# A change to a kernel

A Trainium2 kernel in raw Bass. Each change is traced through the code before it is run; then its result is given, and at the end why.

## The inputs

From the reference program:

~~~python
kernel_name = 'mk_adj_ffn_d1_adj_r2_3f86c5'
~~~

The reference program's inputs, by name, type and shape:

~~~text
x: float32 [8, 2048, 128]
adj: float32 [2048, 2048]
L0_gnn_W: float32 [128, 128]
L0_ffn_W_in: float32 [128, 644]
L0_ffn_conv_w: float32 [384, 4]
L0_ffn_conv_b: float32 [384]
L0_ffn_dt_bias: float32 [4]
L0_ffn_A_log: float32 [4]
L0_ffn_D: float32 [4]
L0_ffn_norm_w: float32 [256]
L0_ffn_W_out: float32 [256, 128]
L0_ffn_W_lin: float32 [128, 128]
L0_ffn_b_lin: float32 [128]
~~~

## The kernel

This version passes the check below. Parts that the changes do not touch are left out, as marked.

~~~python
import concourse.bass as bass
from concourse import mybir
from contextlib import ExitStack
F32 = mybir.dt.float32
F16 = mybir.dt.float16
BF16 = mybir.dt.bfloat16
ACT = mybir.ActivationFunctionType
ALU = mybir.AluOpType
P = 128
B, N, F = 8, 2048, 128
KT = N // P
GC = 4
GT = GC * P
NQ = N // GT
G_ALL = B * NQ
H, HD, DS = 4, 64, 64
DI = H * HD
TAPS = 4
EPS = 1e-5
L_SCALE = 4096.0
X_SCALE = 1024.0
MASKED = -1e30
ATANH = [2.0000000078777487, 0.6666631593508168, 0.4002485372344133, 0.2796141883517147, 0.2817465726146668]
DT_OPS = 10
def over(ap, axis, n):
    a = ap.unsqueeze(axis)
    shape = list(a.shape)
    shape[axis] = n
    return a.to_broadcast(shape)
def gnn_mamba(nc, x, adj, gnn_W, W_in, conv_w, conv_b, dt_bias, A_log, D, norm_w, W_out, W_lin, b_lin, out):
    with ExitStack() as ctx:
        def sb(name, shape, dt=F32):
            return ctx.enter_context(nc.sbuf_tensor(name, shape, dt))
        def sem(name):
            return ctx.enter_context(nc.semaphore(name))
        lap = sb("lap", [P, KT * N])
        S_ = lap[:, :].rearrange("p (k n) -> p k n", k=KT)
        L_ = lap[:, :].bitcast(F16).rearrange("p (k q t n) -> p k q t n", k=KT, q=NQ, t=2)
        lnx = sb("lnx", [P, KT, 2, F], F16)
        xhat = sb("xhat", [P, KT, F])
        gT_xn = sb("gT_xn", [P, GT])
        x1 = sb("x1", [P, NQ, GC, F])
        xnT = sb("xnT", [P, GT])
# ... lines 44 to 46 left out
        xs = sb("xs", [P, 2, 3, GT])
        sz = sb("sz", [P, 2, 2, GT])
        CC = sb("CC", [P, GT])
        Lx = sb("Lx", [P, 2, H, P])
        CE = sb("CE", [P, 2, 2, P])
# ... lines 52 to 59 left out
        ident = sb("ident", [P, P])
# ... lines 61 to 71 left out
        aexp = sb("aexp", [P, H])
        aneg = sb("aneg", [P, H])
        blin = sb("blin", [P, F])
        half = sb("half", [P, 16])
        mone = sb("mone", [P, 16])
        st1 = sb("st1", [P, GC, 6])
        mv1 = sb("mv1", [P, GC, 2])
        rs1 = sb("rs1", [P, GC])
# ... lines 80 to 93 left out
        dce = sb("dce", [P, 2, 2])
        ssm = sb("ssm", [P, GC])
        rms = sb("rms", [P, GC])
        diag = sz[:, 0, :, :].rearrange("p a b -> p (a b)")[:, 0:GT].rearrange("p (t n) -> p t n", t=GC)
        ring = xs[:, :, :, :].rearrange("p a j n -> p (a j) n")
        RING = 6
        ones = sz[:, 1, 0, 0:P]
        rsp = xnT[:, 0:KT * NQ].rearrange("p (k q) -> p k q", k=KT)
        rsum, cinv, negc, msk = (xnT[:, KT * (NQ + i):KT * (NQ + i + 1)] for i in range(4))
        wo = Lx[:, 0, 0:2, :]
        woT = Lx[:, 1, 0:2, :]
        wl = Lx[:, 0, 2, :]
        bank = [ctx.enter_context(nc.psum_tensor(f"bank{i}", [P, 512], F32)) for i in range(8)]
        p_gn, p_front, p_ip, p_diff, p_e, p_y = bank[0], bank[1], bank[2], bank[3], bank[4], bank[5]
        p_tg = [bank[6], bank[7]]
        p_cumT = p_front[0:48, 64:128].bitcast(BF16)
        adj_in = [sem(f"adj_in{i}") for i in range(KT)]
        w_landed = sem("w_landed")
        consts_pool = sem("consts_pool")
# ... lines 113 to 115 left out
        aexp_done, aneg_done = sem("aexp_done"), sem("aneg_done")
        wot_mm, wot_done, wc_mm, wc_done = sem("wot_mm"), sem("wot_done"), sem("wc_mm"), sem("wc_done")
        sym_mm, sym_add = sem("sym_mm"), sem("sym_add")
        relu_done, rsum_done, cinv_done = sem("relu_done"), sem("rsum_done"), sem("cinv_done")
        diag_done, cbc_mm = sem("diag_done"), sem("cbc_mm")
        lt_done, ld_done, lhi_done = sem("lt_done"), sem("ld_done"), sem("lhi_done")
        llo_dve, llo_pool = sem("llo_dve"), sem("llo_pool")
        xh_in = [sem("xh_in0"), sem("xh_in1")]
        st1_done, mv1_done, rs1_done, xh_done = sem("st1_done"), sem("mv1_done"), sem("rs1_done"), sem("xh_done")
        hi_done, lo_done = sem("hi_done"), sem("lo_done")
# ... lines 126 to 145 left out
        def wait(eng, s, value):
            if isinstance(value, int) and value <= 0:
                return
            eng.wait_ge(s, value)
        def wait_apart(eng, s, value):
            wait(eng, s, value)
            if not isinstance(value, int):
                eng.sem_inc(unread, 1)
        def every_step(eng, step):
            for q in range(NQ):
                step(0, q, True, q >= 1, q >= 2, q >= 3)
            with eng.Fori(1, B - 1) as b:
                for q in range(NQ):
                    step(b, q, True, True, True, True)
            for q in range(NQ):
                step(B - 1, q, True, True, True, True)
            for q in range(3):
                step(B, q, False, q < 1, q < 2, True)
        sym_items = []
# ... lines 165 to 167 left out
                sym_items += [(j, i0, n, True), (j, i0, n, False)]
            sym_items.append((j, j, 1, True))
        sym_after = {j: max(m for m, it in enumerate(sym_items) if it[0] == j) + 1 for j in range(KT)}
        relu_items = [(k, q) for last in range(3, KT, 4) for k in range(last + 1) for q in range(NQ)
                      if max(k, 4 * q + 3) <= last and max(k, 4 * q + 3) > last - 4]
        l_items = [(k, q) for q in range(NQ) for k in range(KT)]
        def on_pool(m):
            return m % 3 == 2
        def x_tiles(t, b, q):
            return t[b, q * GT:(q + 1) * GT, :].rearrange("(t p) f -> p t f", p=P)
        def b_and_q(b, q, back):
            return (b, q - back) if q >= back else (b - 1, q - back + NQ)
        def of_parity(b, q, back):
            return 2 * b + (q - back) // 2 + 1
        block = ctx.enter_context(nc.Block())
        @block.sync
        def _(sp):
# ... lines 185 to 200 left out
                                      D.rearrange("(j h) -> h j", h=2)[hh].partition_broadcast(HD)))
                    for dst, src in small:
                        sp.dma_start(dst, src, allow_slow_non_contiguous=True).then_inc(w_landed, 16)
            for q in range(NQ):
                if q >= 2:
                    sp.wait_ge(xh_in[q % 2], 16)
                sp.dma_start(xhat[:, q * GC:(q + 1) * GC, :], x_tiles(x, 0, q)).then_inc(xh_in[q % 2], 16)
            def step(b, q, gn, ap, bk, tl):
                s = b * NQ + q
                if gn:
                    wait(sp, stored[q % 2], 16 * of_parity(b, q, 4))
                    sp.dma_start(x1[:, q, :, :], x_tiles(x, b, q)).then_inc(x_in[q % 2], 16)
                    if not isinstance(b, int) or b < B - 1:
                        sp.wait_ge(lo_done, 4 * b + 4)
                        sp.wait_ge(hi_done, 4 * b + 4)
                        sp.dma_start(xhat[:, q * GC:(q + 1) * GC, :],
                                     x_tiles(x, b + 1, q)).then_inc(xh_in[q % 2], 16)
                if tl:
                    bt, qt = b_and_q(b, q, 3)
                    sp.wait_ge(out_done, s - 2)
                    sp.dma_start(x_tiles(out, bt, qt), x1[:, qt, :, :]).then_inc(stored[qt % 2], 16)
                if ap:
                    g, pr = s - 1, (q - 1) % 2
                    wait_apart(sp, silu_done, 5 * g + 1)
                    wait(sp, ce_done, 4 * g)
                    wait(sp, g_mm, 4 * g)
                    for hh in range(2):
                        sp.dma_start(CC[hh * DS:(hh + 1) * DS, :], xs[DS:2 * DS, pr, 2, :]).then_inc(cc_in, 16)
# ... lines 229 to 232 left out
        def _(pool):
# ... lines 234 to 236 left out
            g_.memset(maskb[:, :], 0.0)
            g_.memset(pick[:, :, :], 0.0)
            g_.memset(half[:, :], -0.5)
            g_.memset(mone[:, :], -1.0)
            g_.memset(zero3[:, :], 0.0)
            g_.memset(onec[:, :], 1.0 / DI)
            g_.memset(ones, 1.0).then_inc(zeroed, 1)
# ... lines 244 to 257 left out
            def rstd1(n):
                wait_apart(pool, mv1_done, n + 1)
                wait_apart(pool, xh_done, n)
                g_.tensor_scalar(rs1[:, :], mv1[:, :, 1], EPS, None, ALU.add).then_inc(rs1_var, 1)
                pool.wait_ge(rs1_var, n + 1)
                g_.tensor_tensor(rs1[:, :], rs1[:, :], half[:, 0:GC], ALU.pow).then_inc(rs1_done, 1)
# ... lines 264 to 271 left out
            g_.tensor_tensor(cinv[:, :], cinv[:, :], msk[:, :], ALU.mult).then_inc(cinv_done, 1)
            pool.wait_ge(cinv_done, 4)
            g_.tensor_scalar(negc[:, :], cinv[:, :], -L_SCALE, None, ALU.mult).then_inc(cinv_done, 1)
            for m, (k, q) in enumerate(l_items):
                if on_pool(m):
                    pool.wait_ge(lhi_done, m + 1)
                    g_.tensor_tensor(L_[:, k, q, 1, :], ring[:, m % RING, :], L_[:, k, q, 0, :],
                                     ALU.subtract).then_inc(llo_pool, 1)
            def chunk_decay_and_ce(h, c):
                cb = c % 2
                pool.wait_ge(e_exp, 4 * h + c + 1)
                wait_apart(pool, yst_done, 4 * h + c - 1)
                g_.tensor_copy(dce[:, cb, :], CE[:, cb, :, P - 1]).then_inc(dce_done, 1)
                if c == 0:
                    pool.wait_ge(cc_in, 32 * h + 32)
                pool.wait_ge(dce_done, 4 * h + c + 1)
                g_.tensor_tensor(CE[:, cb, :, :], CE[:, cb, :, :],
                                 over(CC[:, c * P:(c + 1) * P], 1, 2), ALU.mult).then_inc(ce_done, 1)
            def chunk_xdd(h, c):
                cb = c % 2
                pool.wait_ge(xdt_done, 4 * h + c + 1)
                pool.wait_ge(dcy_done, 4 * h + c + 1)
                wait(pool, mid_mm, 4 * h + c - 1)
                g_.tensor_tensor(xdd[:, cb, :, :, :].rearrange("p h j d -> p j h d"),
                                 xdtp[:, cb, :, 0:HD].rearrange("p (j h) d -> p j h d", h=2),
                                 over(dcy[:, cb, :].rearrange("p (j h) -> p j h", h=2), 3, HD),
                                 ALU.mult).then_inc(xdd_done, 1)
            def split_cum(g, pr):
                pool.wait_ge(ncum_done, g + 1)
                wait_apart(pool, parts_mm, g)
                nc_ = ncum[:, pr, :]
                g_.tensor_copy(parts[:, 0, :], nc_).then_inc(split, 1)
                pool.wait_ge(split, 3 * g + 1)
                g_.tensor_tensor(res[:, :], nc_, parts[:, 0, :], ALU.subtract).then_inc(split, 1)
                wait_apart(pool, split, 3 * g + 2)
                g_.tensor_copy(parts[:, 1, :], res[:, :]).then_inc(split, 1)
                pool.wait_ge(split, 3 * g + 3)
                g_.tensor_tensor(parts[:, 2, :], res[:, :], parts[:, 1, :], ALU.subtract).then_inc(parts_done, 1)
            def step(b, q, gn, ap, bk, tl):
                s = b * NQ + q
                g, h, t = s - 1, s - 2, s - 3
                pa, pb = (q - 1) % 2, q % 2
                last = isinstance(b, int) and b >= B - 1
                if bk:
                    chunk_decay_and_ce(h, 0)
                if tl:
                    pool.wait_ge(ss_done, t + 1)
# ... lines 319 to 324 left out
                    g_.tensor_tensor(rs2[:, :], rs2[:, :], half[:, 0:GC], ALU.pow).then_inc(rs2_done, 1)
                if bk:
                    chunk_xdd(h, 0)
                if bk:
                    chunk_decay_and_ce(h, 1)
                    chunk_xdd(h, 1)
                if ap:
                    qa = (q - 1) % 4
                    pool.wait_ge(xn_done, g + 1)
                    g_.tensor_tensor(x1[:, qa, :, :], x1[:, qa, :, :], over(blin[:, :], 1, GC),
                                     ALU.add).then_inc(xb_done, 1)
                if gn and not last:
                    rstd1(s + NQ)
                if bk:
                    chunk_decay_and_ce(h, 2)
                    chunk_xdd(h, 2)
                if ap:
                    split_cum(g, pa)
                if bk:
                    chunk_decay_and_ce(h, 3)
# ... lines 345 to 353 left out
        def _(act):
            a_ = nc.scalar
            act.wait_ge(w_landed, 16 * 12)
            a_.activation(aexp[:, :], aexp[:, :], ACT.Exp).then_inc(aexp_done, 1)
            act.wait_ge(wot_mm, 1)
            a_.activation(woT, p_front[:, 0:2 * P].rearrange("p (j c) -> p j c", j=2), ACT.Copy).then_inc(wot_done, 1)
            done = 0
            for k, q in relu_items:
                need = sym_after[max(k, 4 * q + 3)]
                if need > done:
                    act.wait_ge(sym_add, need)
                    done = need
                blk = S_[:, k, q * GT:(q + 1) * GT]
                a_.activation(blk, blk, ACT.Relu, accum_out=rsp[:, k, q:q + 1]).then_inc(relu_done, 1)
            def split_hi(kk, count):
                act.wait_ge(xh_done, count)
                a_.activation(lnx[:, 4 * kk:4 * kk + 4, 0, :], xhat[:, 4 * kk:4 * kk + 4, :],
                              ACT.Copy, scale=X_SCALE).then_inc(hi_done, 1)
            for kk in range(4):
                split_hi(kk, kk + 1)
            for m, (k, q) in enumerate(l_items):
                act.wait_ge(lt_done, m + 1)
                if k // 4 == q:
                    act.wait_ge(ld_done, k + 1)
                a_.activation(L_[:, k, q, 0, :], ring[:, m % RING, :], ACT.Copy).then_inc(lhi_done, 1)
            def exps(h, c, pr):
                cb = c % 2
                wait(act, mid_mm, 4 * h + c - 1)
                act.wait_ge(e_mm, 4 * h + c + 1)
                a_.activation(CE[:, cb, :, :], p_e[:, 0:2 * P].rearrange("p (j l) -> p j l", j=2),
                              ACT.Exp).then_inc(e_exp, 1)
                act.wait_ge(diff_mm, 4 * h + c + 1)
                act.wait_ge(ncum_done, h + 1)
                for hh in range(H):
                    last = a_.activation(Lx[:, cb, hh, :], p_diff[:, hh * P:(hh + 1) * P], ACT.Exp,
                                         bias=ncum[:, pr, c * H + hh:c * H + hh + 1])
                last.then_inc(l_exp, 1)
            def conv_in(g, i, j, pr, first):
                n = 3 * g + i
                buf = (pr + i) % 2
                act.wait_ge(ip_mm, 5 * g + i + 1)
                wait(act, conv_done, n - 1)
                if i == 0:
                    wait(act, ss_mm, g - 1)
                    wait(act, out_mm, g - 1)
                wait(act, ip_free, 3 * (g - 1) + i + 1)
                a_.activation(xraw[:, buf, 0:3], zero3[:, 0:3] if first else halo[:, 1 - pr, j, :], ACT.Copy)
                a_.activation(xraw[:, buf, 3:3 + GT], p_ip[:, :], ACT.Copy)
                a_.activation(halo[:, pr, j, :], p_ip[:, GT - 3:GT], ACT.Copy)
                a_.activation(xs[:, pr, j, :], p_ip[:, :], ACT.Identity, bias=cb_[:, j:j + 1],
                              scale=cw[:, j, 3:4]).then_inc(ip_free, 1)
            def step(b, q, gn, ap, bk, tl):
                s = b * NQ + q
                g, h, t = s - 1, s - 2, s - 3
                pa, pb = (q - 1) % 2, q % 2
                last = isinstance(b, int) and b >= B - 1
                hi = gn and q == NQ - 1 and not last
                if bk:
                    exps(h, 1, pb)
                if ap:
                    act.wait_ge(t_mm, g + 1)
                    wait(act, ip_mm, 5 * g)
                    a_.activation(xnT[:, :], p_front[:, :], ACT.Copy).then_inc(xnT_done, 1)
                if bk:
                    exps(h, 2, pb)
                if ap:
                    act.wait_ge(nab_done, g + 1)
                    a_.activation(e_dt[:, :], nab[:, :], ACT.Exp).then_inc(e_done, 1)
                    conv_in(g, 0, 2, pa, (q - 1) % 4 == 0)
                if hi:
                    act.wait_ge(gn_mm, 4 * s + 1)
                    split_hi(0, 4 * (b + 1) + 1)
                if ap:
                    conv_in(g, 1, 0, pa, (q - 1) % 4 == 0)
                if bk:
                    exps(h, 3, pb)
                if ap:
                    act.wait_ge(cum_mm, g + 1)
                    a_.activation(ncum[:, pa, :], p_front[:, 32:48], ACT.Copy, scale=-1.0).then_inc(ncum_done, 1)
                    conv_in(g, 2, 1, pa, (q - 1) % 4 == 0)
# ... lines 434 to 457 left out
                    wait(act, t_mm, s)
                    a_.activation(gT_xn[:, :], p_gn[:, :], ACT.Copy,
                                  scale=1.0 / (L_SCALE * X_SCALE)).then_inc(gT_done, 1)
                if hi:
                    split_hi(3, 4 * (b + 1) + 4)
                if ap:
                    exps(g, 0, pa)
            every_step(act, step)
        @block.vector
        def _(dve):
            v_ = nc.vector
            v_.memset(dce[:, :, :], 0.0)
            for m, (j, i0, n, row) in enumerate(sym_items):
                dve.wait_ge(sym_mm, m + (2 if row and j != i0 else 1))
                dst = S_[:, j, i0 * P:(i0 + n) * P].rearrange("p (i n) -> p i n", i=n) if row \
                    else S_[:, i0:i0 + n, j * P:(j + 1) * P]
                v_.tensor_tensor(dst, dst, bank[m % 8][:, 0:n * P].rearrange("p (i n) -> p i n", i=n),
                                 ALU.add).then_inc(sym_add, 1)
                if m == 12:
                    dve.wait_ge(aexp_done, 1)
                    v_.tensor_scalar(aneg[:, :], aexp[:, :], -1.0, None, ALU.mult).then_inc(aneg_done, 1)
            def norm1(n, q, cs=range(GC)):
                dve.wait_ge(rs1_done, n + 1)
                for c in cs:
                    xt = xhat[:, q * GC + c, :]
                    last = v_.tensor_scalar(xt, xt, mv1[:, c, 0:1], rs1[:, c:c + 1], ALU.subtract, ALU.mult)
                if c == GC - 1:
                    last.then_inc(xh_done, 1)
            def stats1(n, q, nth, cs=range(GC)):
                dve.wait_ge(xh_in[q % 2], 16 * nth)
                for c in cs:
                    last = v_.bn_stats(st1[:, c, :], xhat[:, q * GC + c, :])
                if c == GC - 1:
                    last.then_inc(st1_done, 1)
            def aggr1(n):
                dve.wait_ge(st1_done, n + 1)
                wait_apart(dve, xh_done, n)
                for c in range(GC):
                    last = v_.bn_aggr(mv1[:, c, :], st1[:, c, :])
                last.then_inc(mv1_done, 1)
            def split_lo(kk, count):
                dve.wait_ge(hi_done, count)
                v_.scalar_tensor_tensor(lnx[:, 4 * kk:4 * kk + 4, 1, :], xhat[:, 4 * kk:4 * kk + 4, :], X_SCALE,
                                        lnx[:, 4 * kk:4 * kk + 4, 0, :], ALU.mult, ALU.subtract).then_inc(lo_done, 1)
            for q in range(NQ):
                stats1(q, q, q // 2 + 1)
                aggr1(q)
                norm1(q, q)
                split_lo(q, q + 1)
            dve.wait_ge(wc_mm, 1)
            for j in range(2):
                last = v_.tensor_scalar(wc[:, j, :], p_e[:, j * P:(j + 1) * P], nwc[:, j:j + 1], None, ALU.mult)
            last.then_inc(wc_done, 1)
            dve.wait_ge(relu_done, KT * NQ)
            v_.tensor_reduce(out=rsum[:, :], in_=rsp[:, :, :], axis=mybir.AxisListType.X,
                             op=ALU.add).then_inc(rsum_done, 1)
            dve.wait_ge(cinv_done, 5)
            for q in range(NQ):
                wait(dve, cbc_mm, q)
                v_.tensor_tensor(diag, over(ident[:, :], 1, GC), over(cinv[:, q * GC:(q + 1) * GC], 2, P),
                                 ALU.mult).then_inc(diag_done, 1)
            lo_mine = 0
            def lap_lo(m):
                k, q = l_items[m]
                dve.wait_ge(lhi_done, m + 1)
                v_.tensor_tensor(L_[:, k, q, 1, :], ring[:, m % RING, :], L_[:, k, q, 0, :],
                                 ALU.subtract).then_inc(llo_dve, 1)
            LAG = 3
            for m, (k, q) in enumerate(l_items):
                if m >= RING:
                    if on_pool(m - RING):
                        dve.wait_ge(llo_pool, sum(on_pool(i) for i in range(m - RING + 1)))
                    else:
                        dve.wait_ge(llo_dve, sum(not on_pool(i) for i in range(m - RING + 1)))
                if k == 0:
                    dve.wait_ge(cbc_mm, q + 1)
                v_.scalar_tensor_tensor(ring[:, m % RING, :], S_[:, k, q * GT:(q + 1) * GT], negc[:, k:k + 1],
                                        bank[q][:, :], ALU.mult, ALU.mult).then_inc(lt_done, 1)
                if k // 4 == q:
                    dve.wait_ge(lt_done, m + 1)
                    dg = ring[:, m % RING, (k % 4) * P:(k % 4 + 1) * P]
                    v_.scalar_tensor_tensor(dg, ident[:, :], L_SCALE, dg, ALU.mult, ALU.add).then_inc(ld_done, 1)
                if m >= LAG and not on_pool(m - LAG):
                    lap_lo(m - LAG)
            for m in range(len(l_items) - LAG, len(l_items)):
                if not on_pool(m):
                    lap_lo(m)
            def pre(h, c, pr, first):
                cb = c % 2
                tg = p_tg[cb]
                if first and c == 0:
                    wait(dve, yst_done, 4 * h)
                    v_.memset(state[:, 0, :, :], 0.0)
                dve.wait_ge(g_mm, 4 * h + c + 1)
                wait(dve, mid_mm, 4 * h + c - 1)
                wait(dve, xdd_done, 4 * h + c - 1)
                dve.wait_ge(l_exp, 4 * h + c + 1)
                v_.tensor_copy(dcy[:, cb, :], Lx[:, cb, :, P - 1]).then_inc(dcy_done, 1)
                v_.tensor_tensor(xdtp[:, cb, :, 0:HD], tg[:, 0:DI].rearrange("p (h d) -> p h d", h=H),
                                 over(dtv[:, pr, c * H:(c + 1) * H], 2, HD), ALU.mult).then_inc(xdt_done, 1)
                v_.tensor_copy(Bp[:, cb, DS:2 * DS], tg[:, DI:DI + DS])
                dve.wait_ge(dcy_done, 4 * h + c + 1)
                v_.tensor_tensor(Lx[:, cb, :, :], over(tg[:, 320:448], 1, H), Lx[:, cb, :, :],
                                 ALU.mult).then_inc(m_done, 1)
            def post_state(h, c, js=range(2)):
                cb = c % 2
                dve.wait_ge(mid_mm, 4 * h + c + 1)
                for j in js:
                    for hh in range(2):
                        rows = slice(hh * DS, (hh + 1) * DS)
                        v_.scalar_tensor_tensor(
                            state[rows, 1 - cb, j, hh * HD:(hh + 1) * HD], state[rows, cb, j, hh * HD:(hh + 1) * HD],
                            dce[rows, cb, j:j + 1], p_y[rows, 2 * P + j * HD:2 * P + (j + 1) * HD], ALU.mult, ALU.add)
            def post_y(h, c, pr):
                for j in range(2):
                    xc = xs[:, pr, j, c * P:(c + 1) * P]
                    last = v_.scalar_tensor_tensor(xc, xc, dcol[:, j:j + 1], p_y[:, j * P:(j + 1) * P],
                                                   ALU.mult, ALU.add)
                last.then_inc(yst_done, 1)
# ... lines 577 to 603 left out
            def conv_tap(g, i, j, k, pr):
                buf = (pr + i) % 2
                if k == 2:
                    dve.wait_ge(ip_free, 3 * g + i + 1)
                else:
                    dve.wait_ge(tap, 6 * g + 2 * i + 2 - k)
                acc = xs[:, pr, j, :]
                v_.scalar_tensor_tensor(acc, xraw[:, buf, k:k + GT], cw[:, j, k:k + 1], acc,
                                        ALU.mult, ALU.add).then_inc(tap if k else conv_done, 1)
            def step(b, q, gn, ap, bk, tl):
# ... lines 614 to 618 left out
                last = isinstance(b, int) and b >= B - 1
                ln1 = gn and not last
                nth = 2 * (b + 1) + q // 2 + 1
                if ap:
                    dve.wait_ge(w_mm, g + 1)
                    dve.wait_ge(x_in[pa], 16 * of_parity(b, q, 1))
                    xt = x1[:, qa, :, :]
# ... lines 626 to 640 left out
                    ins.then_inc(mv2_done, 1)
                if bk:
                    pre(h, 0, pb, first)
                if ap:
                    dve.wait_ge(rs2_done, g + 1)
                    for c in range(GC):
                        ins = v_.tensor_scalar(gT_xn[:, c * P:(c + 1) * P], x1[:, qa, c, :], mv2[:, c, 0:1],
# ... lines 648 to 659 left out
                    pre(h, 1, pb, first)
                    post_state(h, 0)
                    post_y(h, 0, pb)
                if ap:
                    dve.wait_ge(dt_mm, g + 1)
                    wait(dve, dA_done, g)
                    v_.tensor_tensor(v_dt[:, :].rearrange("p (c h) -> p c h", h=H),
# ... lines 667 to 672 left out
                    v_.scalar_tensor_tensor(nab[:, :], v_dt[:, :], -1.0, v_dt[:, :], ALU.mult, ALU.min).then_inc(nab_done, 1)
                if bk:
                    pre(h, 2, pb, first)
                if ap:
                    link(g, 0, pa)
                if ln1:
                    stats1(s + NQ, q, nth, [1])
# ... lines 680 to 711 left out
                    conv_tap(g, 1, 0, 2, pa)
                if bk:
                    pre(h, 3, pb, first)
                if ap:
                    conv_tap(g, 1, 0, 1, pa)
                if bk:
                    post_state(h, 2)
# ... lines 719 to 741 left out
        def _(pe):
# ... lines 743 to 762 left out
            pe.wait_ge(wc_done, 1)
            for q in range(NQ):
                pe.wait_ge(diag_done, q + 1)
                t_.matmul(bank[q][:, :], ones, diag.rearrange("p t n -> p (t n)"), start=True,
                          stop=True).then_inc(cbc_mm, 1)
            pe.wait_ge(llo_dve, sum(not on_pool(m) for m in range(len(l_items))))
            pe.wait_ge(llo_pool, sum(on_pool(m) for m in range(len(l_items))))
            def laplacian(b, q, m0, m1):
                s = b * NQ + q
                for m in range(m0, m1):
                    k, term = m // 3, m % 3
                    if m == 0:
                        wait(pe, gT_done, s)
                    if q == 0 and m % 12 == 0:
                        pe.wait_ge(lo_done, 4 * b + m // 12 + 1)
                        pe.wait_ge(hi_done, 4 * b + m // 12 + 1)
                    ins = t_.matmul(p_gn[:, :], lnx[:, k, term // 2, :], L_[:, k, q, term % 2, :],
                                    start=(m == 0), stop=(m == 3 * KT - 1))
                    if m % 12 == 11:
                        ins.then_inc(gn_mm, 1)
            def chunk_in(h, c, pr):
                cb = c % 2
                tg = p_tg[cb]
                cs = slice(c * P, (c + 1) * P)
                rows = cumT[:, pr, :]
                pe.wait_ge(cumT_done, h + 1)
                wait(pe, e_exp, 4 * h + c)
                for j in range(2):
                    ins = t_.matmul(p_e[:, j * P:(j + 1) * P], pick[:, c * H + 2 * j:c * H + 2 * j + 2, :].rearrange("r h d -> r (h d)"),
                                    rows, start=True, stop=True)
                ins.then_inc(e_mm, 1)
                wait(pe, l_exp, 4 * h + c)
                t_.matmul(p_diff[:, :], identb[:, :], over(maskb[:, :], 1, H), start=True, stop=False)
                for hh in range(H):
                    ins = t_.matmul(p_diff[:, hh * P:(hh + 1) * P], over(pick[:, c * H + hh, 0], 1, P), rows,
                                    start=False, stop=(hh == H - 1))
                ins.then_inc(diff_mm, 1)
                if c == 0:
                    pe.wait_ge(silu_done, 5 * h + 3)
                    pe.wait_ge(cc_in, 32 * h + 32)
                wait(pe, m_done, 4 * h + c - 1)
                t_.transpose(tg[:, 0:P], xs[:, pr, 0, cs], ident[:, :])
                t_.transpose(tg[:, P:2 * P], xs[:, pr, 1, cs], ident[:, :])
                t_.transpose(tg[:, DI:DI + DS], xs[0:DS, pr, 2, cs], ident[0:DS, 0:DS])
                t_.matmul(tg[:, 320:448], xs[0:DS, pr, 2, cs], CC[0:DS, cs], start=True, stop=True).then_inc(g_mm, 1)
# ... lines 808 to 826 left out
            def project(g, i):
                col = (DI + 2 * P, DI, DI + P, 0, P)[i]
                if i in (1, 2, 3):
                    pe.wait_ge(ip_free, 3 * g + i)
                else:
                    wait(pe, silu_done, 5 * g + i)
                if i == 0:
                    wait(pe, out_done, g - 1)
                t_.matmul(p_ip[:, :], w_in[:, col:col + P], xnT[:, :], start=True, stop=True).then_inc(ip_mm, 1)
            def step(b, q, gn, ap, bk, tl):
# ... lines 837 to 911 left out
                    project(g, 4)
                if gn:
                    laplacian(b, q, 38, 48)
                if ap:
                    chunk_in(g, 0, pa)
            every_step(pe, step)
_INS = ["x", "adj", "L0_gnn_W", "L0_ffn_W_in", "L0_ffn_conv_w", "L0_ffn_conv_b", "L0_ffn_dt_bias", "L0_ffn_A_log",
        "L0_ffn_D", "L0_ffn_norm_w", "L0_ffn_W_out", "L0_ffn_W_lin", "L0_ffn_b_lin"]
def kernel(**inputs):
# ... lines 921 to 926 left out
    for name in _INS:
        a = _np.ascontiguousarray(inputs[name])
        arrays[f"in_{name}"] = a
        args.append(nc.dram_tensor(f"in_{name}", a.shape, _mybir.dt.from_np(a.dtype), kind="ExternalInput").ap())
    o = nc.dram_tensor("out", (B, N, F), F32, kind="ExternalOutput").ap()
# ... lines 932 to 935 left out
~~~

## The check

Each version is built for the chip and then run in the instruction-level simulator with its race detector on. The run must end, and the outputs must be finite and agree with the reference within bounds. A version can fail by a data race, a semaphore race, a deadlock, NaN or inf, wrong values, a read of memory that it has not written, or a refusal by the build. The simulator fills memory that was never written with NaN and refuses most reads of bytes that still belong to an earlier tile.

## Change 1, to the kernel above

~~~diff
--- before.py
+++ after.py
@@ -73,7 +73,7 @@
         aneg = sb("aneg", [P, H])
         blin = sb("blin", [P, F])
         half = sb("half", [P, 16])
-        mone = sb("mone", [P, 16])
+        negc = sb("negc", [P, KT])
         st1 = sb("st1", [P, GC, 6])
         mv1 = sb("mv1", [P, GC, 2])
         rs1 = sb("rs1", [P, GC])
@@ -94,18 +94,21 @@
         dce = sb("dce", [P, 2, 2])
         ssm = sb("ssm", [P, GC])
         rms = sb("rms", [P, GC])
-        diag = sz[:, 0, :, :].rearrange("p a b -> p (a b)")[:, 0:GT].rearrange("p (t n) -> p t n", t=GC)
-        ring = xs[:, :, :, :].rearrange("p a j n -> p (a j) n")
-        RING = 6
-        ones = sz[:, 1, 0, 0:P]
+        diag = sz[:, 0, :, :].rearrange("p a (t n) -> p a t n", t=GC)
+        ring = [xs[:, 1, 0, :], xs[:, 1, 1, :], xs[:, 1, 2, :], sz[:, 1, 0, :], sz[:, 1, 1, :],
+                Lx[:, 1, :, :].rearrange("p h l -> p (h l)")]
+        RING = len(ring)
+        LAG = 3
+        ones = xs[:, 0, 0, 0:P]
         rsp = xnT[:, 0:KT * NQ].rearrange("p (k q) -> p k q", k=KT)
-        rsum, cinv, negc, msk = (xnT[:, KT * (NQ + i):KT * (NQ + i + 1)] for i in range(4))
+        rsum, cinv, msk = (xnT[:, KT * (NQ + i):KT * (NQ + i + 1)] for i in range(3))
         wo = Lx[:, 0, 0:2, :]
         woT = Lx[:, 1, 0:2, :]
         wl = Lx[:, 0, 2, :]
         bank = [ctx.enter_context(nc.psum_tensor(f"bank{i}", [P, 512], F32)) for i in range(8)]
         p_gn, p_front, p_ip, p_diff, p_e, p_y = bank[0], bank[1], bank[2], bank[3], bank[4], bank[5]
         p_tg = [bank[6], bank[7]]
+        p_col = [p_e, p_y, p_tg[0], p_tg[1]]
         p_cumT = p_front[0:48, 64:128].bitcast(BF16)
         adj_in = [sem(f"adj_in{i}") for i in range(KT)]
         w_landed = sem("w_landed")
@@ -116,7 +119,7 @@
         aexp_done, aneg_done = sem("aexp_done"), sem("aneg_done")
         wot_mm, wot_done, wc_mm, wc_done = sem("wot_mm"), sem("wot_done"), sem("wc_mm"), sem("wc_done")
         sym_mm, sym_add = sem("sym_mm"), sem("sym_add")
-        relu_done, rsum_done, cinv_done = sem("relu_done"), sem("rsum_done"), sem("cinv_done")
+        relu_act, relu_dve, rsum_done, cinv_done = sem("relu_act"), sem("relu_dve"), sem("rsum_done"), sem("cinv_done")
         diag_done, cbc_mm = sem("diag_done"), sem("cbc_mm")
         lt_done, ld_done, lhi_done = sem("lt_done"), sem("ld_done"), sem("lhi_done")
         llo_dve, llo_pool = sem("llo_dve"), sem("llo_pool")
@@ -168,11 +171,20 @@
                 sym_items += [(j, i0, n, True), (j, i0, n, False)]
             sym_items.append((j, j, 1, True))
         sym_after = {j: max(m for m, it in enumerate(sym_items) if it[0] == j) + 1 for j in range(KT)}
-        relu_items = [(k, q) for last in range(3, KT, 4) for k in range(last + 1) for q in range(NQ)
-                      if max(k, 4 * q + 3) <= last and max(k, 4 * q + 3) > last - 4]
+        relu_items = sorted(((k, q) for k in range(KT) for q in range(NQ)), key=lambda it: max(it[0], 4 * it[1] + 3))
+        relu_last = [it for it in relu_items if max(it[0], 4 * it[1] + 3) == KT - 1]
+        relu_of_dve = relu_last[1::2]
         l_items = [(k, q) for q in range(NQ) for k in range(KT)]
         def on_pool(m):
-            return m % 3 == 2
+            return m % 3 != 0
+        def low_halves(m):
+            return sum(not on_pool(i) for i in range(m)), sum(on_pool(i) for i in range(m))
+        def fill(b, q, slot):
+            if isinstance(b, int) and b == 0 and q == 0:
+                return ((KT, 2 * KT), (2 * KT, 3 * KT))[slot] if slot < 2 else (0, 0)
+            if isinstance(b, int) and b == 0 and q == 1:
+                return 3 * KT + 4 * slot, 3 * KT + 4 * slot + 4
+            return 0, 0
         def x_tiles(t, b, q):
             return t[b, q * GT:(q + 1) * GT, :].rearrange("(t p) f -> p t f", p=P)
         def b_and_q(b, q, back):
@@ -201,10 +213,11 @@
                                       D.rearrange("(j h) -> h j", h=2)[hh].partition_broadcast(HD)))
                     for dst, src in small:
                         sp.dma_start(dst, src, allow_slow_non_contiguous=True).then_inc(w_landed, 16)
-            for q in range(NQ):
-                if q >= 2:
-                    sp.wait_ge(xh_in[q % 2], 16)
-                sp.dma_start(xhat[:, q * GC:(q + 1) * GC, :], x_tiles(x, 0, q)).then_inc(xh_in[q % 2], 16)
+                if k in (2, 3, 6, 7):
+                    q = (2, 3, 6, 7).index(k)
+                    if q >= 2:
+                        sp.wait_ge(xh_in[q % 2], 16)
+                    sp.dma_start(xhat[:, q * GC:(q + 1) * GC, :], x_tiles(x, 0, q)).then_inc(xh_in[q % 2], 16)
             def step(b, q, gn, ap, bk, tl):
                 s = b * NQ + q
                 if gn:
@@ -237,7 +250,6 @@
             g_.memset(maskb[:, :], 0.0)
             g_.memset(pick[:, :, :], 0.0)
             g_.memset(half[:, :], -0.5)
-            g_.memset(mone[:, :], -1.0)
             g_.memset(zero3[:, :], 0.0)
             g_.memset(onec[:, :], 1.0 / DI)
             g_.memset(ones, 1.0).then_inc(zeroed, 1)
@@ -272,11 +284,14 @@
             g_.tensor_tensor(cinv[:, :], cinv[:, :], msk[:, :], ALU.mult).then_inc(cinv_done, 1)
             pool.wait_ge(cinv_done, 4)
             g_.tensor_scalar(negc[:, :], cinv[:, :], -L_SCALE, None, ALU.mult).then_inc(cinv_done, 1)
-            for m, (k, q) in enumerate(l_items):
-                if on_pool(m):
-                    pool.wait_ge(lhi_done, m + 1)
-                    g_.tensor_tensor(L_[:, k, q, 1, :], ring[:, m % RING, :], L_[:, k, q, 0, :],
-                                     ALU.subtract).then_inc(llo_pool, 1)
+            def lap_lo(m0, m1):
+                for m in range(m0, m1):
+                    if on_pool(m):
+                        k, q = l_items[m]
+                        pool.wait_ge(lhi_done, m + 1)
+                        g_.tensor_tensor(L_[:, k, q, 1, :], ring[m % RING], L_[:, k, q, 0, :],
+                                         ALU.subtract).then_inc(llo_pool, 1)
+            lap_lo(0, KT)
             def chunk_decay_and_ce(h, c):
                 cb = c % 2
                 pool.wait_ge(e_exp, 4 * h + c + 1)
@@ -312,6 +327,9 @@
                 g, h, t = s - 1, s - 2, s - 3
                 pa, pb = (q - 1) % 2, q % 2
                 last = isinstance(b, int) and b >= B - 1
+                if gn and not ap:
+                    lap_lo(*fill(b, q, 0))
+                    lap_lo(*fill(b, q, 1))
                 if bk:
                     chunk_decay_and_ce(h, 0)
                 if tl:
@@ -325,6 +343,8 @@
                     g_.tensor_tensor(rs2[:, :], rs2[:, :], half[:, 0:GC], ALU.pow).then_inc(rs2_done, 1)
                 if bk:
                     chunk_xdd(h, 0)
+                elif ap:
+                    lap_lo(*fill(b, q, 0))
                 if bk:
                     chunk_decay_and_ce(h, 1)
                     chunk_xdd(h, 1)
@@ -333,11 +353,16 @@
                     pool.wait_ge(xn_done, g + 1)
                     g_.tensor_tensor(x1[:, qa, :, :], x1[:, qa, :, :], over(blin[:, :], 1, GC),
                                      ALU.add).then_inc(xb_done, 1)
+                if ap and not bk:
+                    lap_lo(*fill(b, q, 1))
+                    lap_lo(*fill(b, q, 2))
                 if gn and not last:
                     rstd1(s + NQ)
                 if bk:
                     chunk_decay_and_ce(h, 2)
                     chunk_xdd(h, 2)
+                if ap and not bk:
+                    lap_lo(*fill(b, q, 3))
                 if ap:
                     split_cum(g, pa)
                 if bk:
@@ -355,27 +380,34 @@
             a_ = nc.scalar
             act.wait_ge(w_landed, 16 * 12)
             a_.activation(aexp[:, :], aexp[:, :], ACT.Exp).then_inc(aexp_done, 1)
-            act.wait_ge(wot_mm, 1)
-            a_.activation(woT, p_front[:, 0:2 * P].rearrange("p (j c) -> p j c", j=2), ACT.Copy).then_inc(wot_done, 1)
+            def split_hi(kk, count):
+                act.wait_ge(xh_done, count)
+                a_.activation(lnx[:, 4 * kk:4 * kk + 4, 0, :], xhat[:, 4 * kk:4 * kk + 4, :],
+                              ACT.Copy, scale=X_SCALE).then_inc(hi_done, 1)
             done = 0
             for k, q in relu_items:
                 need = sym_after[max(k, 4 * q + 3)]
                 if need > done:
+                    if max(k, 4 * q + 3) in (9, 11, 13, 15):
+                        kk = (max(k, 4 * q + 3) - 9) // 2
+                        split_hi(kk, kk + 1)
+                    if need == sym_after[KT - 1]:
+                        act.wait_ge(wot_mm, 1)
+                        a_.activation(woT, p_front[:, 0:2 * P].rearrange("p (j c) -> p j c", j=2),
+                                      ACT.Copy).then_inc(wot_done, 1)
                     act.wait_ge(sym_add, need)
                     done = need
-                blk = S_[:, k, q * GT:(q + 1) * GT]
-                a_.activation(blk, blk, ACT.Relu, accum_out=rsp[:, k, q:q + 1]).then_inc(relu_done, 1)
-            def split_hi(kk, count):
-                act.wait_ge(xh_done, count)
-                a_.activation(lnx[:, 4 * kk:4 * kk + 4, 0, :], xhat[:, 4 * kk:4 * kk + 4, :],
-                              ACT.Copy, scale=X_SCALE).then_inc(hi_done, 1)
-            for kk in range(4):
-                split_hi(kk, kk + 1)
-            for m, (k, q) in enumerate(l_items):
-                act.wait_ge(lt_done, m + 1)
-                if k // 4 == q:
-                    act.wait_ge(ld_done, k + 1)
-                a_.activation(L_[:, k, q, 0, :], ring[:, m % RING, :], ACT.Copy).then_inc(lhi_done, 1)
+                if (k, q) not in relu_of_dve:
+                    blk = S_[:, k, q * GT:(q + 1) * GT]
+                    a_.activation(blk, blk, ACT.Relu, accum_out=rsp[:, k, q:q + 1]).then_inc(relu_act, 1)
+            def lap_hi(m0, m1):
+                for m in range(m0, m1):
+                    k, q = l_items[m]
+                    act.wait_ge(lt_done, m + 1)
+                    if k // 4 == q:
+                        act.wait_ge(ld_done, k + 1)
+                    a_.activation(L_[:, k, q, 0, :], ring[m % RING], ACT.Copy).then_inc(lhi_done, 1)
+            lap_hi(0, KT)
             def exps(h, c, pr):
                 cb = c % 2
                 wait(act, mid_mm, 4 * h + c - 1)
@@ -408,14 +440,23 @@
                 pa, pb = (q - 1) % 2, q % 2
                 last = isinstance(b, int) and b >= B - 1
                 hi = gn and q == NQ - 1 and not last
+                if gn and not ap:
+                    lap_hi(*fill(b, q, 0))
+                if gn and bk and not tl:
+                    act.wait_ge(llo_dve, low_halves(len(l_items))[0])
+                    act.wait_ge(llo_pool, low_halves(len(l_items))[1])
                 if bk:
                     exps(h, 1, pb)
+                elif ap:
+                    lap_hi(*fill(b, q, 0))
                 if ap:
                     act.wait_ge(t_mm, g + 1)
                     wait(act, ip_mm, 5 * g)
                     a_.activation(xnT[:, :], p_front[:, :], ACT.Copy).then_inc(xnT_done, 1)
                 if bk:
                     exps(h, 2, pb)
+                elif ap:
+                    lap_hi(*fill(b, q, 1))
                 if ap:
                     act.wait_ge(nab_done, g + 1)
                     a_.activation(e_dt[:, :], nab[:, :], ACT.Exp).then_inc(e_done, 1)
@@ -423,10 +464,14 @@
                 if hi:
                     act.wait_ge(gn_mm, 4 * s + 1)
                     split_hi(0, 4 * (b + 1) + 1)
+                if ap and not bk:
+                    lap_hi(*fill(b, q, 2))
                 if ap:
                     conv_in(g, 1, 0, pa, (q - 1) % 4 == 0)
                 if bk:
                     exps(h, 3, pb)
+                elif ap:
+                    lap_hi(*fill(b, q, 3))
                 if ap:
                     act.wait_ge(cum_mm, g + 1)
                     a_.activation(ncum[:, pa, :], p_front[:, 32:48], ACT.Copy, scale=-1.0).then_inc(ncum_done, 1)
@@ -458,6 +503,8 @@
                     wait(act, t_mm, s)
                     a_.activation(gT_xn[:, :], p_gn[:, :], ACT.Copy,
                                   scale=1.0 / (L_SCALE * X_SCALE)).then_inc(gT_done, 1)
+                if gn and not ap:
+                    lap_hi(*fill(b, q, 1))
                 if hi:
                     split_hi(3, 4 * (b + 1) + 4)
                 if ap:
@@ -467,15 +514,6 @@
         def _(dve):
             v_ = nc.vector
             v_.memset(dce[:, :, :], 0.0)
-            for m, (j, i0, n, row) in enumerate(sym_items):
-                dve.wait_ge(sym_mm, m + (2 if row and j != i0 else 1))
-                dst = S_[:, j, i0 * P:(i0 + n) * P].rearrange("p (i n) -> p i n", i=n) if row \
-                    else S_[:, i0:i0 + n, j * P:(j + 1) * P]
-                v_.tensor_tensor(dst, dst, bank[m % 8][:, 0:n * P].rearrange("p (i n) -> p i n", i=n),
-                                 ALU.add).then_inc(sym_add, 1)
-                if m == 12:
-                    dve.wait_ge(aexp_done, 1)
-                    v_.tensor_scalar(aneg[:, :], aexp[:, :], -1.0, None, ALU.mult).then_inc(aneg_done, 1)
             def norm1(n, q, cs=range(GC)):
                 dve.wait_ge(rs1_done, n + 1)
                 for c in cs:
@@ -499,49 +537,76 @@
                 dve.wait_ge(hi_done, count)
                 v_.scalar_tensor_tensor(lnx[:, 4 * kk:4 * kk + 4, 1, :], xhat[:, 4 * kk:4 * kk + 4, :], X_SCALE,
                                         lnx[:, 4 * kk:4 * kk + 4, 0, :], ALU.mult, ALU.subtract).then_inc(lo_done, 1)
-            for q in range(NQ):
-                stats1(q, q, q // 2 + 1)
-                aggr1(q)
-                norm1(q, q)
-                split_lo(q, q + 1)
+            for m, (j, i0, n, row) in enumerate(sym_items):
+                dve.wait_ge(sym_mm, m + (2 if row and j != i0 else 1))
+                dst = S_[:, j, i0 * P:(i0 + n) * P].rearrange("p (i n) -> p i n", i=n) if row \
+                    else S_[:, i0:i0 + n, j * P:(j + 1) * P]
+                v_.tensor_tensor(dst, dst, bank[m % 8][:, 0:n * P].rearrange("p (i n) -> p i n", i=n),
+                                 ALU.add).then_inc(sym_add, 1)
+                if m == 30:
+                    dve.wait_ge(aexp_done, 1)
+                    v_.tensor_scalar(aneg[:, :], aexp[:, :], -1.0, None, ALU.mult).then_inc(aneg_done, 1)
+                if m + 1 == sym_after[j]:
+                    if j in (7, 9, 11, 13):
+                        stats1((j - 7) // 2, (j - 7) // 2, (j - 7) // 4 + 1)
+                    if j in (11, 13, 15):
+                        split_lo((j - 11) // 2, (j - 11) // 2 + 1)
+                    if j in (7, 9, 11, 13):
+                        aggr1((j - 7) // 2)
+                    if j % 2 == 0 and j >= 8:
+                        norm1((j - 8) // 2, (j - 8) // 2)
+            for n, (k, q) in enumerate(relu_of_dve):
+                blk = S_[:, k, q * GT:(q + 1) * GT]
+                v_.scalar_tensor_tensor(blk, blk, 0.0, blk, ALU.max, ALU.max,
+                                        accum_out=rsp[:, k, q:q + 1]).then_inc(relu_dve, 1)
+            dve.wait_ge(relu_act, len(relu_items) - len(relu_of_dve))
+            dve.wait_ge(relu_dve, len(relu_of_dve))
+            v_.tensor_reduce(out=rsum[:, :], in_=rsp[:, :, :], axis=mybir.AxisListType.X,
+                             op=ALU.add).then_inc(rsum_done, 1)
+            split_lo(3, 4)
             dve.wait_ge(wc_mm, 1)
             for j in range(2):
                 last = v_.tensor_scalar(wc[:, j, :], p_e[:, j * P:(j + 1) * P], nwc[:, j:j + 1], None, ALU.mult)
             last.then_inc(wc_done, 1)
-            dve.wait_ge(relu_done, KT * NQ)
-            v_.tensor_reduce(out=rsum[:, :], in_=rsp[:, :, :], axis=mybir.AxisListType.X,
-                             op=ALU.add).then_inc(rsum_done, 1)
-            dve.wait_ge(cinv_done, 5)
-            for q in range(NQ):
-                wait(dve, cbc_mm, q)
-                v_.tensor_tensor(diag, over(ident[:, :], 1, GC), over(cinv[:, q * GC:(q + 1) * GC], 2, P),
+            def diagonal(q):
+                dve.wait_ge(cinv_done, 5)
+                wait(dve, cbc_mm, q - 1)
+                v_.tensor_tensor(diag[:, q % 2, :, :], over(ident[:, :], 1, GC), over(cinv[:, q * GC:(q + 1) * GC], 2, P),
                                  ALU.mult).then_inc(diag_done, 1)
-            lo_mine = 0
             def lap_lo(m):
-                k, q = l_items[m]
-                dve.wait_ge(lhi_done, m + 1)
-                v_.tensor_tensor(L_[:, k, q, 1, :], ring[:, m % RING, :], L_[:, k, q, 0, :],
-                                 ALU.subtract).then_inc(llo_dve, 1)
-            LAG = 3
-            for m, (k, q) in enumerate(l_items):
-                if m >= RING:
-                    if on_pool(m - RING):
-                        dve.wait_ge(llo_pool, sum(on_pool(i) for i in range(m - RING + 1)))
-                    else:
-                        dve.wait_ge(llo_dve, sum(not on_pool(i) for i in range(m - RING + 1)))
-                if k == 0:
-                    dve.wait_ge(cbc_mm, q + 1)
-                v_.scalar_tensor_tensor(ring[:, m % RING, :], S_[:, k, q * GT:(q + 1) * GT], negc[:, k:k + 1],
-                                        bank[q][:, :], ALU.mult, ALU.mult).then_inc(lt_done, 1)
-                if k // 4 == q:
-                    dve.wait_ge(lt_done, m + 1)
-                    dg = ring[:, m % RING, (k % 4) * P:(k % 4 + 1) * P]
-                    v_.scalar_tensor_tensor(dg, ident[:, :], L_SCALE, dg, ALU.mult, ALU.add).then_inc(ld_done, 1)
-                if m >= LAG and not on_pool(m - LAG):
-                    lap_lo(m - LAG)
-            for m in range(len(l_items) - LAG, len(l_items)):
-                if not on_pool(m):
-                    lap_lo(m)
+                if m >= 0 and not on_pool(m):
+                    k, q = l_items[m]
+                    dve.wait_ge(lhi_done, m + 1)
+                    v_.tensor_tensor(L_[:, k, q, 1, :], ring[m % RING], L_[:, k, q, 0, :],
+                                     ALU.subtract).then_inc(llo_dve, 1)
+            def lap(m0, m1):
+                for m in range(m0, m1):
+                    k, q = l_items[m]
+                    if m >= RING:
+                        if on_pool(m - RING):
+                            dve.wait_ge(llo_pool, low_halves(m - RING + 1)[1])
+                        else:
+                            dve.wait_ge(llo_dve, low_halves(m - RING + 1)[0])
+                    if k == 0:
+                        dve.wait_ge(cbc_mm, q + 1)
+                    v_.scalar_tensor_tensor(ring[m % RING], S_[:, k, q * GT:(q + 1) * GT], negc[:, k:k + 1],
+                                            p_col[q][:, :], ALU.mult, ALU.mult).then_inc(lt_done, 1)
+                    if k // 4 == q:
+                        dve.wait_ge(lt_done, m + 1)
+                        dg = ring[m % RING][:, (k % 4) * P:(k % 4 + 1) * P]
+                        v_.scalar_tensor_tensor(dg, ident[:, :], L_SCALE, dg, ALU.mult, ALU.add).then_inc(ld_done, 1)
+                    if m - LAG not in drained:
+                        lap_lo(m - LAG)
+            drained = range(KT - LAG, KT)
+            diagonal(0)
+            diagonal(1)
+            lap(0, 4)
+            diagonal(2)
+            lap(4, 8)
+            diagonal(3)
+            lap(8, KT)
+            for m in drained:
+                lap_lo(m)
             def pre(h, c, pr, first):
                 cb = c % 2
                 tg = p_tg[cb]
@@ -619,6 +684,9 @@
                 last = isinstance(b, int) and b >= B - 1
                 ln1 = gn and not last
                 nth = 2 * (b + 1) + q // 2 + 1
+                if gn and not ap:
+                    lap(*fill(b, q, 0))
+                    lap(*fill(b, q, 1))
                 if ap:
                     dve.wait_ge(w_mm, g + 1)
                     dve.wait_ge(x_in[pa], 16 * of_parity(b, q, 1))
@@ -641,6 +709,8 @@
                     ins.then_inc(mv2_done, 1)
                 if bk:
                     pre(h, 0, pb, first)
+                elif ap:
+                    lap(*fill(b, q, 0))
                 if ap:
                     dve.wait_ge(rs2_done, g + 1)
                     for c in range(GC):
@@ -660,6 +730,8 @@
                     pre(h, 1, pb, first)
                     post_state(h, 0)
                     post_y(h, 0, pb)
+                elif ap:
+                    lap(*fill(b, q, 1))
                 if ap:
                     dve.wait_ge(dt_mm, g + 1)
                     wait(dve, dA_done, g)
@@ -673,6 +745,8 @@
                     v_.scalar_tensor_tensor(nab[:, :], v_dt[:, :], -1.0, v_dt[:, :], ALU.mult, ALU.min).then_inc(nab_done, 1)
                 if bk:
                     pre(h, 2, pb, first)
+                elif ap:
+                    lap(*fill(b, q, 2))
                 if ap:
                     link(g, 0, pa)
                 if ln1:
@@ -712,6 +786,10 @@
                     conv_tap(g, 1, 0, 2, pa)
                 if bk:
                     pre(h, 3, pb, first)
+                elif ap:
+                    lap(*fill(b, q, 3))
+                    for m in range(len(l_items) - LAG, len(l_items)):
+                        lap_lo(m)
                 if ap:
                     conv_tap(g, 1, 0, 1, pa)
                 if bk:
@@ -763,16 +841,17 @@
             pe.wait_ge(wc_done, 1)
             for q in range(NQ):
                 pe.wait_ge(diag_done, q + 1)
-                t_.matmul(bank[q][:, :], ones, diag.rearrange("p t n -> p (t n)"), start=True,
+                t_.matmul(p_col[q][:, :], ones, diag[:, q % 2, :, :].rearrange("p t n -> p (t n)"), start=True,
                           stop=True).then_inc(cbc_mm, 1)
-            pe.wait_ge(llo_dve, sum(not on_pool(m) for m in range(len(l_items))))
-            pe.wait_ge(llo_pool, sum(on_pool(m) for m in range(len(l_items))))
             def laplacian(b, q, m0, m1):
                 s = b * NQ + q
                 for m in range(m0, m1):
                     k, term = m // 3, m % 3
                     if m == 0:
                         wait(pe, gT_done, s)
+                        if isinstance(b, int) and b == 0:
+                            pe.wait_ge(llo_dve, low_halves(KT * (q + 1))[0])
+                            pe.wait_ge(llo_pool, low_halves(KT * (q + 1))[1])
                     if q == 0 and m % 12 == 0:
                         pe.wait_ge(lo_done, 4 * b + m // 12 + 1)
                         pe.wait_ge(hi_done, 4 * b + m // 12 + 1)
@@ -912,6 +991,8 @@
                     project(g, 4)
                 if gn:
                     laplacian(b, q, 38, 48)
+                if ap and not bk:
+                    pe.wait_ge(lt_done, len(l_items))
                 if ap:
                     chunk_in(g, 0, pa)
             every_step(pe, step)
~~~

### Trace

1. The hunks in diff order.
 - Buffers: `mone` out, `negc` [P,16] in. `diag` doubles over `sz[:,0]`, `ring` becomes six pieces of `xs[:,1]`, `sz[:,1]` and `Lx[:,1]`, `ones` moves to `xs[:,0,0]`, and `p_col` is banks 4 to 7.
 - Semaphores: `relu_done` splits into `relu_act` and `relu_dve`.
 - Lists: `relu_items` sorted, `relu_of_dve`, new `on_pool`, `low_halves`, `fill`.
 - sync: first `xhat` loads issued at k in (2,3,6,7).
 - Pool: `mone` memset out; `lap_lo` in pieces.
 - Act: `split_hi` and `woT` inside the relu loop; `lap_hi` in pieces.
 - DVE: layernorm inside the symmetrise loop, nine relus on DVE, `diagonal`, `lap` in pieces.
 - PE: columns into `p_col`, low-half waits per q, a `lt_done` wait before the first `chunk_in`.

2. Space and names. `mone` and `negc` are both 16 floats per partition, so the total is unchanged. `negc` is written by Pool's `tensor_scalar(negc, cinv, -L_SCALE)`, whose increment makes `cinv_done` 5, and `diagonal` waits for 5 before the first `lap`. Leaving `xnT` matters, since Act writes `xnT` at s = 1 while items 52 to 63 still need `negc`. Pool lines 264 to 271 are left out, so a use of `mone` there cannot be checked.

3. Ring against the first steps. `fill` runs m = 16..47 at s = 0 and 48..63 at s = 1. At s = 1 the parity `pa` is 0, so `conv_in` writes `xs[:,0]`; `exps(g,0,pa)` has c = 0 and so writes `Lx[:,0]`; the ring holds parity 1. At s = 2 `exps(0,1)` writes `Lx[:,1]`, slot 5, and later parity-1 `conv_in` writes follow. Act first waits `llo_dve` and `llo_pool` at the full counts `low_halves(64)`, under `gn and bk and not tl`, which is true only at s = 2. That closes the reuse.

4. `woT` lies in `Lx[:,1,0:2]`, slot 5. DVE waits `wc_mm` 1 before any `lap`, so m = 5 overwrites it after its read. `ones` in `xs[:,0,0]` is overwritten by `conv_in(0,1,0)`; Act has by then passed `lt_done` 49, which DVE gives only after `cbc_mm` 4 at m = 48. Ordered.

5. Banks. `p_col[0]` is `p_e`, also the `wc` product; PE waits `wc_done` before the first column matmul. `chunk_in(0,0)` writes `p_e`, `p_diff` and `p_tg[0]` only after `lt_done` 64, so the banks are released. Unprinted step lines on PE cannot be judged.

6. Deadlock by counts. First call: `drained` is 13..15; m = 15 does `lap_lo(12)`, then 13..15 follow and only 15 is DVE's. At s = 0, m = 16..18 skip 13..15, and m = 19 does 16. m = 38 needs low half 32 (Pool, 32 % 3 = 2), which needs `lhi_done` 33, given by Act's second fill after `gT_done`. That needs PE's tile 0, which waits for the first 16 low halves and for `lo_done` and `hi_done` up to 4, all given before s = 0. No cycle.

7. At s = 1, m = 51 reuses 45's slot: `lap_lo(45)` ran at m = 48. m = 60..63 reuse 54..57; 55 is in Pool's slot 1, and 56 and 57 in its slot 2, before `rstd1(5)`, and Act's slot 2 follows `conv_in(0)`. DVE's `conv_tap(1,0,2)` needs `ip_free` 2, which Act gives after `lap_hi(56,60)`, and DVE issued `lap(56,60)` earlier. m = 63 then `lap_lo(60)` needs `lhi_done` 61 from Act after `conv_in(1)`. The tail 61..63 has only 63 on DVE. The chain ends.

8. First layernorm in the symmetrise loop. Tile 0: `stats1` and `aggr1` after j = 7, `norm1` after j = 8, Act's `split_hi(0)` at key 9 waits `xh_done` 1, `split_lo(0)` after j = 11. Tile 3: stats after j = 13, `norm1` after j = 14, Act at key 15, `split_lo(3)` after the relus. At j = 15 `split_lo(2)` waits `hi_done` 3, given at key 13, before Act's wait for j = 13. No cycle here either.

9. The DVE relus. Key 15 has 19 items: (0,3)..(14,3), (15,0)..(15,3). `[1::2]` gives (1,3),(3,3),...,(13,3),(15,0),(15,2), nine. `relu_act` 55 plus `relu_dve` 9 makes 64, and both are awaited before the reduction, so `rsp` is complete.

10. Is `v_.scalar_tensor_tensor(blk, blk, 0.0, blk, ALU.max, ALU.max, accum_out=...)` right? The element value is relu. `rsp` must hold a sum; whether this accumulator adds or follows the second max is not stated by the Trainium skill. It stays open as a risk of wrong values.

11. Who wrote `blk`, and what orders it? DVE's own `v_.tensor_tensor(dst, dst, bank..., ALU.add).then_inc(sym_add, 1)`. Before, Act alone did every relu, after `act.wait_ge(sym_add, need)`. Act keeps that wait; the loop `for n, (k, q) in enumerate(relu_of_dve)` on DVE opens with no wait on `sym_add`.

12. Could another wait cover it? For j = 15 there are nine items, L-8..L: four pairs (i0 = 0, 4, 8, 12) and the diagonal. L-7 is the first column item, `S_[:, 0:4, 15*P:16*P]`, which holds the last quarter of block (1,3). The last DVE waits are `sym_mm` L+1 and then `hi_done` 3. With `bank[m % 8]`, bank reuse for item L calls for item L-8's add; PE's own waits are left out, but L-7 lies outside that reuse. `hi_done` 3 comes from Act after it has seen only j = 12. So adds L-7..L-1 have no semaphore path to the relus that read them: L-7 to (1,3) and (3,3), L-1 to (13,3), and row items to (15,2).

13. Does the same queue suffice? On VectorE, "the Trainium skill", page "VectorE: DVE Perf Modes", says the pipeline drain does not make a same-engine read after write safe and that a semaphore, or an intervening DVE op, removes the stale read. Here `split_lo(2)` and other adds intervene, so on silicon values may come out right. A race detector judges declared order. The kernel states such order by waits elsewhere, even at a distance: `act.wait_ge(ncum_done, h + 1)` before Act reads its own `ncum`, `wait(dve, yst_done, 4 * h)` before DVE's own `state` memset, `dve.wait_ge(lt_done, m + 1)` before the diagonal fix.

14. The later read of those relu blocks by `lap` is ordered by `relu_dve` 9. The gap is only between `sym_add` and the nine relus.

15. Weighing. The slot chains, banks and buffer reuse close. The certain gap is the missing `sym_add` wait before DVE reads and rewrites blocks that its own adds wrote; it occurs on every schedule and before the accumulator doubt could show in an output. The forecast is a data race, with some chance that the detector accepts DVE's queue order with ops in between, which would leave a pass.

Verdict before the run: it fails with a data race (chance of passing: 36 in 100).

### Result

The version failed with a data race.

~~~text
RaceCondition: Single-core race (core 0)
READ(lap) without proper synchronization with prior op WRITE(lap) which is DVE instruction #133, but this READ is only synchronized with DVE instructions through #132.
Prior Instruction I-3078 : DVE TensorTensor wait:S[sym_mm]>=81 out=[dt.float32@lap_set+1920:[[32768, 128], [2048, 4], [1, 128]]] in=[dt.float32@lap_set+1920:[[32768, 128], [2048, 4], [1, 128]], dt.float32@bank0_set:[[512, 128], [1, 512]]] op=AluOpType.add  update:S[sym_add]++1
Current Instruction I-3095 : DVE TensorScalarPtr out=[dt.float32@lap_set+3584:[[32768, 128], [1, 512]], dt.float32@xnT_set+7:[[512, 128], [1, 1]]] in=[dt.float32@lap_set+3584:[[32768, 128], [1, 512]], 0, dt.float32@lap_set+3584:[[32768, 128], [1, 512]]] op0=AluOpType.max reverse0=False op1=AluOpType.max reverse1=False apply_transpose=False is_tensor_scalar_addr=False is_scalar_tensor_tensor=True is_tensor_tensor_scan=False negate_second_output=False  update:S[relu_dve]++1
~~~

## Trying a fix

Steps 11 and 12 found this fault. DVE #133, prior instruction I-3078, is add m = 80, L-7, with `sym_mm` 81, out at `lap` +1920. I-3095 is the relu of (1,3), at +3584, writing `xnT` +7. DVE had been synchronized only through #132.

~~~diff
--- before.py
+++ after.py
@@ -556,4 +556,5 @@
                     if j % 2 == 0 and j >= 8:
                         norm1((j - 8) // 2, (j - 8) // 2)
+            dve.wait_ge(sym_add, len(sym_items))
             for n, (k, q) in enumerate(relu_of_dve):
                 blk = S_[:, k, q * GT:(q + 1) * GT]
~~~

The list holds 72 off-diagonal items and 16 diagonal ones, and each add gives one increment, so all 88 increments of `sym_add` come from adds ahead of DVE's wait; no other engine is needed, and no deadlock arises. All nine relus then follow every add. The main risk is `accum_out` of the double max: if it does not sum, the row sums become wrong values. A bank or stage hazard in left-out PE lines could also show, but the printed chains close. Chance of passing: 80 in 100.

The patched version passed the check.

The pass shows that the race is gone and that no other fault the check can see was hidden behind it; the patched version was not run on a chip. The patch cures the fault and keeps the nine relus on DVE, at the price that the first of them also waits for later adds it does not read. The forecast's 72 off-diagonal items, and so its 88, assume `i0` in steps of 4: that loop header is left out.

## Why change 1 failed

The deciding rule, that DVE order alone is no ordering for the race detector, is in the message; the Trainium skill's page "VectorE: DVE Perf Modes" bears it out for a read after a write on one engine. Before the change Act did each relu after its own `sym_add` wait. That page's measurement found one intervening DVE op enough to remove the stale read. At least the diagonal add or `split_lo` intervenes here, so a chip would likely be unharmed (not run).

The trace in hindsight. The forecast of a data race was right, and steps 11 and 12 decided it.

Step 6 is false at "m = 19 does 16": 16 % 3 = 1 is Pool's, so DVE's first low half there is 18, at m = 21. Step 7 is false at "56 and 57 in its slot 2": 57 % 3 = 0 is DVE's, done by `lap_lo(57)` at m = 60. Step 12 is too wide at "row items to (15,2)": with `i0` in steps of 4, only the row item L-4 writes that block. None of these changes the outcome.

Step 10's doubt about the accumulator applies to the patched version too, and its pass settles it for the simulator. Step 12's bank reuse rested on left-out PE lines; the message agrees with it, since #132, just before #133, is the add L-8. Step 5 left PE lines unjudged. Step 15's doubt whether the detector accepts queue order is settled: it does not.

To carry over. When work moves to the engine that produced its input, check that the consumer's old wait on the producer's semaphore moves too: here the adds' `sym_add` wait stayed on Act only, and DVE queue order did not replace it for the race detector.
